# A change to a kernel

A Trainium2 kernel in raw Bass. Each change is traced through the code before it is run; then its result is given, and at the end why.

## The inputs

The reference program's inputs, by name, type and shape:

~~~text
x: float32 [32, 128, 512]
ctx_512: float32 [32, 128, 128]
g_xattn: float32 [1]
g_ffn: float32 [1]
L0_ffn_Wg1: float32 [8, 512]
L0_ffn_Wg2: float32 [8, 8]
L0_ffn_Wup: float32 [8, 256, 512]
L0_ffn_bup: float32 [8, 256]
L0_ffn_Wdown: float32 [8, 512, 256]
L0_ffn_bdown: float32 [8, 512]
~~~

## The kernel

This version passes the check below. Parts that the changes do not touch are left out, as marked.

~~~python
import concourse.bass as bass
from concourse import mybir
from contextlib import ExitStack
F32 = mybir.dt.float32
F32R = mybir.dt.float32r
BF16 = mybir.dt.bfloat16
I32 = mybir.dt.int32
U32 = mybir.dt.uint32
ALU = mybir.AluOpType
ACT = mybir.ActivationFunctionType
X_AXIS = mybir.AxisListType.X
P = 128
B, S, D = 32, 128, 512
KV, G, HD = 8, 4, 16
H = KV * G
E, HE = 8, 256
DC, HC = D // P, HE // P
PAIRS = KV // 2
ROWS32 = 2 * HD
HALF = G * P
SEG = tuple(range(10, B + 1, 2))
GAP = SEG[1] - SEG[0]
LEVELS = len(SEG)
STAGES = LEVELS + 1
GROUPS = STAGES * E
KNOWN = 4
SURE = (KNOWN + 1) * E
PAIR = 2 * E
PAD = 64
REGION = B * S + P
ROWS = E * REGION
TILES = 2 * B + E - 1
EARLY = 2 * SEG[0] - (E - 1)
MIDDLE = 2 * SEG[KNOWN - 1]
PARTS = ((0, MIDDLE), (MIDDLE, TILES))
LATE = B - 4
WCHUNK = 512
WCOLS = E * (DC * HE + HC * D)
DOWN0 = E * DC * HE
EPS = 1e-5
TAB0 = 24
SPIN_FIRST = 10
SPIN_NEXT = 4
UP = 12582912.0
O_LOAD, O_NORM, O_S, O_ST, O_OUT, O_GATE, O_ROUTE, O_SLOT = range(8)
STEPS = B + O_SLOT
SOLO = B - 1 + O_GATE
YRING = 5
RRING = 5
LAG = 9
RING = 4
LOADS = 4
def valid(b, n=B):
    return not isinstance(b, int) or 0 <= b < n
def wait(eng, sem, value):
    if not isinstance(value, int) or value > 0:
        eng.wait_ge(sem, value)
def pipeline(step, steps, unroll):
    for s in range(steps):
        step(s, s % unroll)
def tiles_through(n):
    return 2 * n + E - 1
def level_of(m):
    return next(n for n in SEG if m < n)
def beside(s, j):
    return j % 2 == 1 and (s == O_S or (s == O_ST and j < 2))
def mix_steps():
    out, at = [], 0
    for m in range(B):
        at = max(at, 10 * (tiles_through(level_of(m)) + LAG))
        out.append(at // 10)
        at += 14
    return out
MIX = mix_steps()
TSTEPS = MIX[-1] + 8
def mixed_at(s):
    return [m for m in range(B) if MIX[m] == s]
def block_kernel(nc, x_d, ctx_d, gx_d, gf_d, wg1_d, wg2_d, w_d, bup_d, bdn_d, out_d):
    slots_d = nc.dram_tensor("slots", (ROWS, D), F32, kind="Internal").ap()
    y_d = nc.dram_tensor("expert_out", (TILES * P, D), F32, kind="Internal").ap()
    x2_d = nc.dram_tensor("x2_scratch", (B, S, D), F32, kind="Internal").ap()
    top = ExitStack()
    with top:
        def sb(name, shape, dt, stack=top):
            return stack.enter_context(nc.sbuf_tensor(name, shape, dt))
        def sem(name):
            return top.enter_context(nc.semaphore(name))
# ... lines 88 to 101 left out
        z_s = [sb(f"z_s{i}", [P, D], F32, p12) for i in range(RING)]
# ... lines 103 to 129 left out
        before = sb("before", [P, P], BF16, p1)
# ... lines 131 to 165 left out
        p1.close()
        p2 = ExitStack()
        bup = sb("bup", [P, E * HE], F32, p2)
        zh = [sb(f"zh{i}", [P, D], F32R, p2) for i in range(2)]
        zl = [sb(f"zl{i}", [P, D], F32R, p2) for i in range(2)]
        u_sb = [sb(f"u_sb{i}", [P, HE], F32, p2) for i in range(2)]
        t_sb = [sb(f"t_sb{i}", [P, HE], F32, p2) for i in range(2)]
        hh = [sb(f"hh{i}", [P, HE], F32R, p2) for i in range(2)]
        hl = [sb(f"hl{i}", [P, HE], F32R, p2) for i in range(2)]
        y_sb = [sb(f"y_sb{i}", [P, D], F32, p2) for i in range(2)]
        bdn = sb("bdn", [P, E * D], F32, p2)
        r_in = [sb("r_in0", [P, D], F32, p2)]
        pt = ExitStack()
        low = sb("low", [P, GROUPS], F32, pt)
        from_slot = sb("from_slot", [P, LEVELS * PAIR], F32, pt)
        back = sb("back", [P, LEVELS * PAIR], F32, pt)
        back_by = sb("back_by", [P, LEVELS * PAIR], F32, pt)
        shift = sb("shift", [P, 2 * B], F32, pt)
        newest = [sb(f"newest{i}", [P, PAD + GROUPS], F32, pt) for i in range(2)]
        cells = sb("cells", [P, (LEVELS - 1) * 2 * GAP * PAIR], F32, pt)
        pt.close()
        r_in += [sb(f"r_in{i}", [P, D], F32, p2) for i in range(1, RRING)]
        y1 = [sb(f"y1_{i}", [P, D], F32, p2) for i in range(YRING)]
        y2 = [sb(f"y2_{i}", [P, D], F32, p2) for i in range(YRING)]
        p2.close()
        p12.close()
        s_ps = top.enter_context(nc.psum_tensor("s_ps", [P, 2 * HALF], F32))
        st_ps = top.enter_context(nc.psum_tensor("st_ps", [P, 2 * HALF], F32))
        bank_q, bank_a, bank_b, bank_c = (top.enter_context(nc.psum_tensor(f"bank_{n}", [P, 512], F32)) for n in "qabc")
        bank = [s_ps[:, 0:512], s_ps[:, 512:1024], st_ps[:, 0:512], st_ps[:, 512:1024],
                bank_q[:, :], bank_a[:, :], bank_b[:, :], bank_c[:, :]]
        const_ready = sem("const_ready")
        const_dma = sem("const_dma")
        gate_ready, spin_ready = sem("gate_ready"), sem("spin_ready")
        x_loaded = [sem(f"x_loaded{i}") for i in range(2)]
        c_loaded = [sem(f"c_loaded{i}") for i in range(2)]
        res_loaded = [sem(f"res_loaded{i}") for i in range(2)]
        w_loaded = sem("w_loaded")
        w_hi_done, w_lo_done = sem("w_hi_done"), sem("w_lo_done")
        n_stats, n_mv, n_ve, n_rs, n_done = (sem(f"n_{n}") for n in ("stats", "mv", "ve", "rs", "done"))
# ... lines 206 to 210 left out
        exp_done = [sem(f"exp_done{i}") for i in range(2)]
        pv_done, o_copied, on_done = sem("pv_done"), sem("o_copied"), sem("on_done")
        rden_done, att_done, res_done = (sem(n) for n in ("rden_done", "att_done", "res_done"))
        res_stored = [sem(f"res_stored{i}") for i in range(2)]
# ... lines 215 to 217 left out
            sem(n) for n in ("zt_done", "zt_copied", "lg1_done", "th_done", "lg2_done", "lg_copied"))
        top_done, idx_done, idxf_done, masks_done, m12_done, gap_done = (
            sem(n) for n in ("top_done", "idx_done", "idxf_done", "masks_done", "m12_done", "gap_done"))
        rank_done, pos_done, run_done, slot_done, sloti_done, slotall_done = (
            sem(n) for n in ("rank_done", "pos_done", "run_done", "slot_done", "sloti_done", "slotall_done"))
        scattered = [sem(f"scattered{i}") for i in range(RING)]
        bup_loaded, bdn_loaded, late_half, late_done = (
            sem(n) for n in ("bup_loaded", "bdn_loaded", "late_half", "late_done"))
        tab_step, zero_done, ends_done, pads_done, exp2_done, coef_step, rows_done = (
            sem(n) for n in ("tab_step", "zero_done", "ends_done", "pads_done", "exp2_done", "coef_step", "rows_done"))
        tab_in = [sem(f"tab_in{i}") for i in range(2)]
        tile_loaded = [sem(f"tile_loaded{i}") for i in range(RING)]
        ft_done, zh_done, zl_done, up_done, u_done, tanh_done, h_done = (
            sem(n) for n in ("ft_done", "zh_done", "zl_done", "up_done", "u_done", "tanh_done", "h_done"))
        ht_done, hh_done, hl_done, dn_done, y_done = (sem(n) for n in ("ht_done", "hh_done", "hl_done", "dn_done", "y_done"))
        y_stored = [sem(f"y_stored{i}") for i in range(2)]
        held = [sem(f"held{i}") for i in range(1)]
        y1_loaded = [sem(f"y1_loaded{i}") for i in range(YRING)]
        y2_loaded = [sem(f"y2_loaded{i}") for i in range(YRING)]
        r_loaded = [sem(f"r_loaded{i}") for i in range(RRING)]
        mix1, scaled, mix2 = sem("mix1"), sem("scaled"), sem("mix2")
        stored = [sem(f"stored{i}") for i in range(RRING)]
        def expert_of(eng, t):
            return eng.value_load(tab_e[0:1, bass.ds(t, 1)], min_val=0, max_val=E - 1)
        block = top.enter_context(nc.Block())
        def ring2(b, p, per=16):
            return (b - p) * (per // 2) + per
        def ring4(b, q, per):
            return (b - q) * (per // 4) + per
        def scattered_all(eng):
            for b in range(B - RING, B):
                eng.wait_ge(scattered[b % RING], ring4(b, b % RING, 32))
        @block.sync
        def _(sp):
            def first_tiles():
                for b in range(SEG[0] - RING, SEG[0]):
                    sp.wait_ge(scattered[b % RING], ring4(b, b % RING, 32))
                sp.wait_ge(tab_in[0], 32)
                for t in range(RING):
                    row = sp.value_load(tab_r[0:1, t:t + 1], min_val=0, max_val=ROWS - P)
                    sp.dma_start(z_s[t][:, :], slots_d[bass.ds(row, P), :]).then_inc(tile_loaded[t], 16)
            def step(s, u):
                if s == SOLO:
                    sp.wait_ge(pv_done, 2 * B)
                    sp.wait_ge(on_done, 2 * B)
                    sp.dma_start(bdn[:, :], bdn_d.to_broadcast([P, E * D])).then_inc(bdn_loaded, 16)
                b, p = s - O_LOAD, (u - O_LOAD) % 2
                if valid(b):
                    wait(sp, n_done, b - 1)
                    sp.dma_start(x_in[p][:, :], x_d[bass.ds(b, 1), :, :].rearrange("a s d -> (a s) d")).then_inc(x_loaded[p], 16)
                    wait(sp, kt_done, b - 1)
                    wait(sp, v_done, b - 1)
                    sp.dma_start(c_in[p][:, :], ctx_d[bass.ds(b, 1), :, :].rearrange("a s d -> (a s) d")).then_inc(c_loaded[p], 16)
                b, p = s - O_OUT, (u - O_OUT) % 2
                if valid(b):
                    wait(sp, z_done, b - 1)
                    wait(sp, res_stored[p], ring2(b - 2, p))
                    sp.dma_start(x_res[p][:, :], x_d[bass.ds(b, 1), :, :].rearrange("a s d -> (a s) d")).then_inc(res_loaded[p], 16)
                b = s - O_LOAD
                if valid(b):
                    wait(sp, w_lo_done, b)
                    sp.dma_start(wst[:, :], w_d[bass.ds(b, 1), :, :].rearrange("a p n -> (a p) n")).then_inc(w_loaded, 16)
                b, p = s - O_GATE, (u - O_GATE) % 2
                if valid(b):
                    sp.wait_ge(res_done, b + 1)
                    sp.dma_start(x2_d[bass.ds(b, 1), :, :].rearrange("a s d -> (a s) d"), x_res[p][:, :]).then_inc(res_stored[p], 16)
                if s == SOLO - 2:
                    sp.wait_ge(w_lo_done, B)
# ... lines 286 to 292 left out
            def load_residual(m):
                wait(sp, stored[m % RRING], 16 * (m // RRING))
                sp.dma_start(r_in[m % RRING][:, :], x2_d[m:m + 1, :, :].rearrange("a s d -> (a s) d")
                             ).then_inc(r_loaded[m % RRING], 16)
            def store_mixed(m):
                if m < LATE:
                    sp.wait_ge(mix2, m + 1)
                else:
                    sp.wait_ge(late_done, m - LATE + 1)
                sp.dma_start(out_d[m:m + 1, :, :].rearrange("a s d -> (a s) d"), r_in[m % RRING][:, :]
                             ).then_inc(stored[m % RRING], 16)
            def load_tile(n):
                sp.wait_ge(ft_done, n - RING + 1)
                row = sp.value_load(tab_r[0:1, n:n + 1], min_val=0, max_val=ROWS - P)
                sp.dma_start(z_s[n % RING][:, :], slots_d[bass.ds(row, P), :]).then_inc(tile_loaded[n % RING], 16)
            for n in range(RING, RING + 3):
                load_tile(n)
            for s in range(TSTEPS):
                t, p = s - 4, s % 2
                if valid(t, TILES):
                    sp.wait_ge(y_done, t + 1)
                    sp.dma_start(y_d[t * P:(t + 1) * P, :], y_sb[p][:, :]).then_inc(y_stored[p], 16)
                if s == EARLY - 3:
                    scattered_all(sp)
                    sp.wait_ge(pads_done, 16 * E)
                if 4 <= s < EARLY + RING - 3:
                    load_tile(s + 3)
                if s == 6:
                    sp.wait_ge(ends_done, 1)
                    sp.wait_ge(zero_done, 1)
                    _, found = nc.values_load_multi_w_load_instructions(
                        ends[0:1, :], engines=[mybir.EngineType.SP], min_val=0, max_val=ROWS - P,
                        skip_runtime_bounds_check_because="an expert's rows end within its region")
                if 6 <= s < 6 + E // 2:
                    for row in found[2 * (s - 6):2 * (s - 5)]:
                        sp.dma_start(slots_d[bass.ds(row, P), :], r_in[0][:, :]).then_inc(pads_done, 16)
                if 20 <= s < 20 + RRING:
                    if s == 20:
# ... lines 331 to 333 left out
                        for b in range(B - 2, B):
                            sp.wait_ge(res_stored[b % 2], ring2(b, b % 2))
                    load_residual(s - 20)
                for m in mixed_at(s - 3):
# ... lines 338 to 341 left out
            for q in range(RRING):
                sp.wait_ge(stored[q], 16 * len(range(q, B, RRING)))
        @block.gpsimd
        def _(pool):
            g = nc.gpsimd
            def hold(i, n):
                wait(pool, held[i], n)
                g.tensor_tensor(tock[:, i:i + 1], tick[:, :], tick[:, :], ALU.mult).then_inc(held[i], 1)
# ... lines 350 to 383 left out
            def step_of(ins):
                link[0] += 1
                ins.then_inc(tab_step, 1)
            def then(ins):
                step_of(ins)
                pool.wait_ge(tab_step, link[0])
            def tiles_up(caps, counts):
                then(g.tensor_scalar(caps, counts, 1.0 / P, 0.5 - 0.5 / P, ALU.mult, ALU.add))
                then(g.tensor_scalar(caps, caps, UP, None, ALU.add))
                then(g.tensor_scalar(caps, caps, -UP, None, ALU.add))
# ... lines 394 to 409 left out
            def add_up(t, n, down):
                while n > down:
                    n //= 2
                    then(g.tensor_tensor(t[..., 0:n], t[..., 0:n], t[..., n:2 * n], ALU.add))
            def sum_step(i, far, n):
                then(g.tensor_tensor(scan[1 - i][:, PAD:PAD + n], scan[i][:, PAD:PAD + n],
                                     scan[i][:, PAD - far:PAD + n - far], ALU.add))
            def highest_yet(a, b, pad, n, far):
                while far < n:
                    here, there = a[:, pad:pad + n], b[:, pad:pad + n]
                    then(g.tensor_tensor(there, a[:, pad - far:pad + n - far], here, ALU.subtract))
                    then(g.tensor_scalar(there, there, 0.0, None, ALU.max))
                    then(g.tensor_tensor(there, there, here, ALU.add))
                    a, b, far = b, a, 2 * far
                return a[:, pad:pad + n]
# ... lines 425 to 478 left out
            def by_stage(t, lo=0, hi=STAGES):
                return t[:, lo * E:hi * E].rearrange("p (j e) -> p j e", e=E)
            def bases(n):
                return filled[:, 0:E].unsqueeze(1).to_broadcast([P, n, E])
# ... lines 483 to 495 left out
            def pairs_of(t):
                return t[:, :].rearrange("p (j e c) -> p j e c", e=E, c=2)
            def ways_back():
                step_of(g.tensor_copy(pairs_of(from_slot)[:, :, :, 0], bases(LEVELS)))
                then(g.tensor_scalar(pairs_of(from_slot)[:, :, :, 1], by_stage(cap, 0, LEVELS), float(P), None, ALU.mult))
                step_of(g.tensor_copy(pairs_of(back)[:, :, :, 0], by_stage(low, 0, LEVELS)))
                step_of(g.tensor_copy(pairs_of(back)[:, :, :, 1], by_stage(row0, 1)))
                then(g.tensor_tensor(pairs_of(from_slot)[:, :, :, 1], pairs_of(from_slot)[:, :, :, 1], bases(LEVELS),
                                     ALU.add))
                then(g.tensor_tensor(back_by[:, 1:LEVELS * PAIR], back[:, 1:LEVELS * PAIR],
                                     back[:, 0:LEVELS * PAIR - 1], ALU.subtract))
                then(g.tensor_copy(back_by[:, :].rearrange("p (j c) -> p j c", c=PAIR)[:, :, 0],
                                   back[:, :].rearrange("p (j c) -> p j c", c=PAIR)[:, :, 0]))
            def rows_of(lo, hi):
                first, last = (SEG[lo - 1] if lo else 0), SEG[hi - 1]
                nj, each = hi - lo, 2 * (last - first) // (hi - lo)
                cols = slice(2 * first, 2 * last)
                c = cells[:, 0:nj * each * PAIR].rearrange("p (j n c) -> p j n c", j=nj, c=PAIR)
                def per_level(t):
                    return (t[:, lo * PAIR:hi * PAIR].rearrange("p (j c) -> p j c", c=PAIR).unsqueeze(2)
                            .to_broadcast([P, nj, each, PAIR]))
                then(g.tensor_tensor(
                    c, slot_all[:, cols].rearrange("p (j n) -> p j n", j=nj).unsqueeze(3).to_broadcast(
                        [P, nj, each, PAIR]), per_level(from_slot), ALU.subtract))
                then(g.tensor_scalar(c, c, 0.0, None, ALU.is_ge))
                then(g.tensor_tensor(c, c, per_level(back_by), ALU.mult))
                add_up(c, PAIR, 1)
                then(g.tensor_tensor(shift[:, cols].rearrange("p (j n) -> p j n", j=nj),
                                     slot_all[:, cols].rearrange("p (j n) -> p j n", j=nj), c[:, :, :, 0],
                                     ALU.subtract))
                g.tensor_copy(rows_all[:, cols], shift[:, cols]).then_inc(rows_done, 1)
            def step(s, u):
# ... lines 528 to 531 left out
                def weight_rest(b):
                    pool.wait_ge(w_hi_done, b + 1)
                    g.tensor_tensor(w_lo[:, bass.ds(b * WCHUNK, WCHUNK)], wst[:, :],
                                    w_hi[:, bass.ds(b * WCHUNK, WCHUNK)].bitcast(F32),
                                    ALU.subtract).then_inc(w_lo_done, 1)
                if valid(b1) and s > O_OUT:
                    pool.wait_ge(nm_lo, min(b3 + 1, B))
                    weight_rest(b1)
                if valid(b5):
                    pool.wait_ge(res_loaded[p5_], ring2(b5, p5_))
                    pool.wait_ge(att_done, 2 * b5 + 2)
                    g.tensor_tensor(x_res[p5_][:, :], x_res[p5_][:, :], z[q5][:, :], ALU.add).then_inc(res_done, 1)
# ... lines 544 to 565 left out
                if valid(b7):
                    pool.wait_ge(sloti_done, b7 + 1)
                    hold(0, b7)
                    for j in range(2):
                        g.indirect_dma_start(
                            out=slots_d, out_offset=bass.IndirectOffsetOnAxis(ap=slot_i[q7][:, j:j + 1], axis=0),
                            in_=z[q7][:, :], in_offset=None).then_inc(scattered[q7], 16)
                if s == SOLO:
                    pool.wait_ge(st_done[1], 2 * B)
                    pool.wait_ge(on_done, 2 * B)
                    g.memset(r_in[0][:, :], 0.0).then_inc(zero_done, 1)
            pipeline(step, STEPS, RING)
            pool.wait_ge(run_done, B)
            for n in range(11):
                table(1, n)
            pool.wait_ge(slotall_done, B)
            scattered_all(pool)
            for b in range(B - 2, B):
                pool.wait_ge(res_stored[b % 2], ring2(b, b % 2))
            newest_tiles()
            ways_back()
            rows_of(0, 1)
            rows_of(1, LEVELS)
            def stored_through(n):
                for p in range(2):
                    pool.wait_ge(y_stored[p], ring2(n - 1 - (n - 1 - p) % 2, p))
            def gather(m, n):
                for j, (y, done, read) in enumerate(((y2, y2_loaded, mix1), (y1, y1_loaded, mix2))):
                    if m - YRING < LATE:
                        wait(pool, read, m - YRING + 1)
                    else:
                        pool.wait_ge(late_done, m - YRING - LATE + 1)
                    g.indirect_dma_start(out=y[m % YRING][:, :], out_offset=None,
                                         in_=y_d[0:tiles_through(n) * P, :],
                                         in_offset=bass.IndirectOffsetOnAxis(
                                             ap=rows_all[:, 2 * m + 1 - j:2 * m + 2 - j], axis=0)
                                         ).then_inc(done[m % YRING], 16)
            for s in range(TSTEPS):
                for m in mixed_at(s - 2):
                    if m >= LATE:
                        continue
                    pool.wait_ge(r_loaded[m % RRING], 16 * (m // RRING + 1))
                    pool.wait_ge(mix1, m + 1)
                    pool.wait_ge(h_done, min(s - 1, TILES))
                    g.tensor_tensor(r_in[m % RRING][:, :], r_in[m % RRING][:, :], y1[m % YRING][:, :],
                                    ALU.add).then_inc(mix2, 1)
# ... lines 612 to 618 left out
        def _(act):
# ... lines 620 to 627 left out
            def gate_tanh(b):
                act.wait_ge(lg1_done, b + 1)
                wait(act, lg2_done, b)
                a.activation(th_sb[:, :], bank_c[0:E, S:2 * S], ACT.Tanh).then_inc(th_done, 1)
            def gate_rows(b):
                act.wait_ge(zt_done, b + 1)
                wait(act, lg1_done, b)
                a.activation(z_t[:, :], bank_c[:, :], ACT.Copy).then_inc(zt_copied, 1)
            def finished_rows(b, q, p):
                act.wait_ge(o_shift, b + 1)
                a.activation(z[q][:, :], x_res[p][:, :], ACT.Identity, bias=shift_o[:, 0:1],
                             scale=rs_o[:, 0:1]).then_inc(z_done, 1)
            def step(s, u):
# ... lines 641 to 645 left out
                def exps(b, half, i):
                    act.wait_ge(st_done[half], 2 * b + i + 1)
                    if i == 0:
                        wait(act, pv_done, 2 * b + half - 1)
                    out = probs[:, :].rearrange("t (h k j n) -> t h k j n", h=2, k=2, j=2)[:, half, :, i, :]
                    a.activation(out, st_ps[:, :].rearrange("t (k n) -> t k n", k=2), ACT.Exp,
                                 scale=HD ** -0.5).then_inc(exp_done[half], 1)
                def o_out(b, grp):
                    act.wait_ge(pv_done, 2 * b + grp + 1)
                    wait(act, on_done, 2 * b + grp)
                    a.activation(o_sb[:, :], bank_a[:, :], ACT.Copy).then_inc(o_copied, 1)
                def queries_and_keys():
                    act.wait_ge(kt_done, b1 + 1)
                    wait(act, st_done[1], 2 * (b1 - 4) + 2)
                    for i in range(2):
                        a.activation(k_t[r1][:, i * P:(i + 1) * P], bank_c[:, 0:P], ACT.Copy,
                                     scale=parity[:, i:i + 1]).then_inc(kt_copied, 1)
                    act.wait_ge(qt_done, b1 + 1)
                    a.activation(q_t[r1][:, :], bank_q[:, :], ACT.Copy).then_inc(qt_copied, 1)
                def weight_chunk():
                    if valid(s):
                        act.wait_ge(w_loaded, 16 * (s + 1))
                        a.activation(w_hi[:, bass.ds(s * WCHUNK, WCHUNK)], wst[:, :],
                                     ACT.Copy).then_inc(w_hi_done, 1)
# ... lines 670 to 685 left out
                if valid(b1):
                    act.wait_ge(c_loaded[p1_], ring2(b1, p1_))
                    wait(act, pv_done, 2 * (b1 - 3))
                    a.activation(v_aug[r1][:, :].rearrange("p (k c) -> p k c", c=32)[:, :, 0:HD],
                                 c_in[p1_][:, :].rearrange("p (k d) -> p k d", d=HD), ACT.Copy,
# ... lines 691 to 707 left out
            def hidden(t):
                p = t % 2
                act.wait_ge(ht_done, t + 1)
                wait(act, dn_done, t - 1)
                a.activation(hh[p][:, :], bank[4 + p][:, 0:HE], ACT.Copy).then_inc(hh_done, 1)
            def tile_rows(t):
                p = t % 2
                act.wait_ge(ft_done, t + 1)
                wait(act, up_done, t - 1)
                a.activation(zh[p][:, :], bank[p][:, :], ACT.Copy).then_inc(zh_done, 1)
                n = t + RING
                if n < TILES:
# ... lines 720 to 729 left out
            def tile_tanh(t):
                p = t % 2
                act.wait_ge(u_done, t + 1)
                wait(act, ht_done, t - 1)
                a.activation(t_sb[p][:, :], u_sb[p][:, :], ACT.Tanh, scale=0.5).then_inc(tanh_done, 1)
# ... lines 735 to 778 left out
        def _(dve):
            v = nc.vector
            def constants():
                dve.wait_ge(const_ready, 20)
                dve.wait_ge(parity_done, 2)
                v.tensor_reduce(parity[:, 1:2], tooth[:, :], X_AXIS, ALU.add).then_inc(parity_done, 1)
                dve.wait_ge(parity_done, 3)
                v.tensor_scalar(parity[:, 0:1], parity[:, 1:2], -1.0, 1.0, ALU.mult, ALU.add).then_inc(parity_done, 1)
                dve.wait_ge(parity_done, 4)
                for i in range(2):
                    v.tensor_copy(pick[i][:, :], parity[:, i:i + 1].to_broadcast([P, P])).then_inc(pick_done, 1)
            def weights_sum(b, grp):
                o = bank_b[:, :].rearrange("p (g k c) -> p g k c", g=G, c=32)
                dve.wait_ge(on_done, 2 * b + grp + 1)
                v.reciprocal(rden[:, :].rearrange("p (g k) -> p g k", g=G), o[:, :, :, HD]).then_inc(rden_done, 1)
            def attend(b, q, grp):
                o = bank_b[:, :].rearrange("p (g k c) -> p g k c", g=G, c=32)
                dve.wait_ge(rden_done, 2 * b + grp + 1)
                if grp == 0:
                    wait(dve, scattered[q], ring4(b - RING, q, 32))
                v.tensor_tensor(
                    z[q][:, :].rearrange("p (k g d) -> p g k d", g=G, d=HD)[:, :, 4 * grp:4 * grp + 4, :],
                    o[:, :, :, 0:HD],
                    rden[:, :].rearrange("p (g k) -> p g k", g=G).unsqueeze(3).to_broadcast([P, G, 4, HD]),
                    ALU.mult).then_inc(att_done, 1)
            link = [0]
            def then(ins):
                link[0] += 1
                ins.then_inc(coef_step, 1)
                dve.wait_ge(coef_step, link[0])
            def weights_of_choices(n):
                if n == 0:
                    dve.wait_ge(exp2_done, 1)
                    then(v.tensor_scalar(coef[0][:, :], egap[:, :], 1.0, None, ALU.add))
                if n == 1:
                    then(v.reciprocal(coef[0][:, :], coef[0][:, :]))
                if n == 2:
                    dve.wait_ge(gate_ready, 1)
                    then(v.tensor_scalar(coef[0][:, :], coef[0][:, :], gates[:, 1:2], None, ALU.mult))
                if n == 3:
                    v.tensor_tensor(coef[1][:, :], coef[0][:, :], egap[:, :], ALU.mult).then_inc(coef_step, 1)
            def both_masks(b, p):
                dve.wait_ge(masks_done, 2 * b + 2)
                v.tensor_tensor(m12[p][:, :], m1[p][:, :], m2[p][:, :], ALU.add).then_inc(m12_done, 1)
            def place(b, counts):
                dve.wait_ge(rank_done, b + 1)
                wait(dve, run_done, b)
                v.tensor_tensor(pos[:, :], counts[:, 0:E], filled[:, bass.ds(b * E, E)], ALU.add).then_inc(pos_done, 1)
                v.tensor_tensor(filled[:, bass.ds(b * E + E, E)], filled[:, bass.ds(b * E, E)],
                                counts[:, E:2 * E], ALU.add).then_inc(run_done, 1)
            def slots(b, p):
                dve.wait_ge(pos_done, b + 1)
                v.tensor_tensor_reduce(out=junk[:, 0:E], in0=m1[p][:, :], in1=pos[:, :], scale=1.0,
                                       scalar=0.0, op0=ALU.mult, op1=ALU.add,
                                       accum_out=slot_f[:, 0:1]).then_inc(slot_done, 1)
                v.tensor_tensor_reduce(out=junk[:, E:2 * E], in0=m2[p][:, :], in1=pos[:, :], scale=1.0,
                                       scalar=0.0, op0=ALU.mult, op1=ALU.add,
                                       accum_out=slot_f[:, 1:2]).then_inc(slot_done, 1)
            def slots_out(b, q):
                dve.wait_ge(slot_done, 2 * b + 2)
                v.tensor_copy(slot_i[q][:, :], slot_f[:, :]).then_inc(sloti_done, 1)
                v.tensor_copy(slot_all[:, bass.ds(b * 2, 2)], slot_f[:, :]).then_inc(slotall_done, 1)
            def logits(b, p, sums):
                dve.wait_ge(lg2_done, b + 1)
                v.tensor_copy(lg_sb[p][:, :], sums[:, 0:E]).then_inc(lg_copied, 1)
            def highest(b, p):
                dve.wait_ge(lg_copied, b + 1)
                v.max(top8[:, :], lg_sb[p][:, :]).then_inc(top_done, 1)
            def choices(b, p):
                dve.wait_ge(top_done, b + 1)
                v.tensor_scalar(gap_all[:, bass.ds(b, 1)], top8[:, 1:2], top8[:, 0:1], None,
                                ALU.subtract).then_inc(gap_done, 1)
                v.max_index(idx8[:, :], top8[:, :], lg_sb[p][:, :]).then_inc(idx_done, 1)
            def choices_out(b):
                dve.wait_ge(idx_done, b + 1)
                v.tensor_copy(idxf[:, :], idx8[:, 0:2]).then_inc(idxf_done, 1)
            def masks(b, p):
                dve.wait_ge(idxf_done, b + 1)
                v.tensor_scalar(m1[p][:, :], e_no[:, :], idxf[:, 0:1], None,
                                ALU.is_equal).then_inc(masks_done, 1)
                v.tensor_scalar(m2[p][:, :], e_no[:, :], idxf[:, 1:2], None,
                                ALU.is_equal).then_inc(masks_done, 1)
            def step(s, u):
# ... lines 862 to 869 left out
                def maxima(j):
                    half, i = j // 2, j % 2
                    src = st_ps if beside(s, j) else s_ps
                    dve.wait_ge(s_done, 4 * b2 + j + 1)
                    out = (nmax[p2_][:, :].rearrange("s (g k) -> s g k", g=G)[:, 2 * i:2 * i + 2, 4 * half:4 * half + 4]
                           .rearrange("s g (r c) -> s r g c", r=2))
                    v.tensor_reduce(out, src[:, :].rearrange("s (r g c t) -> s r g c t", r=2, g=2, c=2),
                                    X_AXIS, ALU.max, negate=True).then_inc(max_done, 1)
                def statistics():
                    dve.wait_ge(x_loaded[p0_], ring2(b0, p0_))
                    wait(dve, n_mv, b0)
                    v.bn_stats(st_n[:, :], x_in[p0_][:, :]).then_inc(n_stats, 1)
                    dve.wait_ge(n_stats, b0 + 1)
                    v.bn_aggr(mv_n[p0_][:, :], st_n[:, :]).then_inc(n_mv, 1)
# ... lines 884 to 905 left out
                if valid(b1):
                    dve.wait_ge(n_rs, b1 + 1)
                    wait(dve, qt_done, b1)
                    v.tensor_scalar(q_perm[:, :].rearrange("s (g k d) -> s k g d", g=G, d=HD),
                                    x_in[p1_][:, :].rearrange("s (k g d) -> s k g d", g=G, d=HD),
                                    mv_n[p1_][:, 0:1], rs_n[p1_][:, :], ALU.subtract, ALU.mult).then_inc(n_done, 1)
                if valid(b2):
                    maxima(1)
                if valid(b0) and s <= O_ST:
                    statistics()
                if valid(b7):
                    choices(b7, p7_)
                if valid(b7):
                    choices_out(b7)
                if valid(b7):
                    masks(b7, p7_)
                if valid(b5):
                    dve.wait_ge(res_done, b5 + 1)
                    v.bn_stats(st_o[:, :], x_res[p5_][:, :]).then_inc(o_stats, 1)
                if valid(b7):
                    both_masks(b7, p7_)
                if valid(b5):
                    dve.wait_ge(o_stats, b5 + 1)
                    wait(dve, o_shift, b5)
                    v.bn_aggr(mv_o[:, :], st_o[:, :]).then_inc(o_mv, 1)
                if valid(b2):
                    maxima(2)
                if valid(b7):
                    place(b7, bank_a)
                if valid(b4):
                    weights_sum(b4, 0)
                if valid(b7):
                    slots(b7, p7_)
                if valid(b4):
                    attend(b4, q4, 0)
                if valid(b7):
                    slots_out(b7, q7)
                if valid(b2):
                    maxima(3)
            pipeline(step, SOLO, RING)
            expert = {}
            def experts(t):
                if valid(t, TILES) and t not in expert:
                    dve.wait_ge(tab_in[0 if t < MIDDLE else 1], 32)
                    last = min(t + LOADS, MIDDLE if t < MIDDLE else TILES)
                    _, found = nc.values_load_multi_w_load_instructions(
                        tab_e[0:1, t:last], engines=[mybir.EngineType.DVE], min_val=0, max_val=E - 1,
                        skip_runtime_bounds_check_because="an entry counts the true ones of E comparisons, less one")
                    expert.update(zip(range(t, last), found))
            def hidden_rest(t):
                p = t % 2
                dve.wait_ge(hh_done, t + 1)
                wait(dve, dn_done, t - 1)
                v.tensor_tensor(hl[p][:, :], bank[4 + p][:, 0:HE], hh[p][:, :].bitcast(F32),
                                ALU.subtract).then_inc(hl_done, 1)
            def rows_rest(t):
                p = t % 2
                dve.wait_ge(zh_done, t + 1)
                wait(dve, up_done, t - 1)
                v.tensor_tensor(zl[p][:, :], bank[p][:, :], zh[p][:, :].bitcast(F32),
                                ALU.subtract).then_inc(zl_done, 1)
            def biased(t):
                p = t % 2
                if t == 0:
                    dve.wait_ge(bup_loaded, 16)
                dve.wait_ge(up_done, t + 1)
                wait(dve, tanh_done, t - 1)
                v.tensor_tensor(u_sb[p][:, :], bank[2 + p][:, 0:HE], bup[:, bass.ds(expert[t] * HE, HE)],
                                ALU.add).then_inc(u_done, 1)
            def out_rows(t):
                p = t % 2
                if t == 0:
                    dve.wait_ge(bdn_loaded, 16)
                dve.wait_ge(dn_done, t + 1)
                wait(dve, y_stored[p], ring2(t - 2, p))
                v.scalar_tensor_tensor(y_sb[p][:, :], bank[4 + p][:, :], 0.5, bdn[:, bass.ds(expert[t] * D, D)],
                                       ALU.mult, ALU.add).then_inc(y_done, 1)
            def gated(t):
                p = t % 2
                dve.wait_ge(tanh_done, t + 1)
                wait(dve, ht_done, t - 1)
                v.scalar_tensor_tensor(t_sb[p][:, :], t_sb[p][:, :], 1.0, u_sb[p][:, :], ALU.add,
                                       ALU.mult).then_inc(h_done, 1)
            def mixed_late(m):
                i, y, r = m - LATE, m % YRING, m % RRING
                dve.wait_ge(r_loaded[r], 16 * (m // RRING + 1))
                dve.wait_ge(y2_loaded[y], 16 * (m // YRING + 1))
                v.scalar_tensor_tensor(r_in[r][:, :], y2[y][:, :], coef[1][:, m:m + 1], r_in[r][:, :],
                                       ALU.mult, ALU.add).then_inc(late_half, 1)
                dve.wait_ge(late_half, i + 1)
                dve.wait_ge(y1_loaded[y], 16 * (m // YRING + 1))
                v.scalar_tensor_tensor(r_in[r][:, :], y1[y][:, :], coef[0][:, m:m + 1], r_in[r][:, :],
                                       ALU.mult, ALU.add).then_inc(late_done, 1)
            def tile_step(s):
                if valid(s - 3, TILES):
                    hidden_rest(s - 3)
                if valid(s - 1, TILES):
                    rows_rest(s - 1)
                if valid(s - 2, TILES):
                    biased(s - 2)
                if valid(s - 4, TILES):
# ... lines 1007 to 1084 left out
        def _(pe):
            t_ = nc.tensor
            def turn_over(n):
                for _ in range(n):
                    t_.matmul(bank_a[:, :], spin[:, 0:P], spin[:, :], start=True, stop=True)
# ... lines 1090 to 1093 left out
            def gate_first(b, half):
                if b == 0 and half == 0:
                    pe.wait_ge(const_dma, 64)
                if half == 0:
                    pe.wait_ge(zt_copied, b + 1)
                tokens = slice(half * S // 2, (half + 1) * S // 2)
                for c in range(DC):
                    last = t_.matmul(bank_c[0:E, S:2 * S][:, tokens], wg1[:, c * E:(c + 1) * E],
                                     z_t[:, P * c:P * c + P][:, tokens], start=(c == 0), stop=(c == DC - 1))
                if half == 1:
                    last.then_inc(lg1_done, 1)
            def gate_second(b, sums):
                pe.wait_ge(th_done, b + 1)
                t_.matmul(sums[:, 0:E], th_sb[:, :], wg2[:, :], start=True, stop=True).then_inc(lg2_done, 1)
            def rank(b, p, counts):
                pe.wait_ge(m12_done, b + 1)
                t_.matmul(counts[:, 0:E], before[:, :], m12[p][:, :], start=True, stop=True)
                t_.matmul(counts[:, E:2 * E], ones_b[:, :], m12[p][:, :], start=True,
                          stop=True).then_inc(rank_done, 1)
            def rows_back(b, grp):
                pe.wait_ge(o_copied, 2 * b + grp + 1)
                for g_ in range(G):
                    last = t_.transpose(bank_b[:, P * g_:P * g_ + P], o_sb[:, S * g_:S * g_ + S], ident_f[:, :])
                last.then_inc(on_done, 1)
            def gate_rows(q):
                for c in range(DC):
                    last = t_.transpose(bank_c[:, P * c:P * c + P], z[q][:, P * c:P * c + P], ident_f[:, :])
                last.then_inc(zt_done, 1)
            def step(s, u):
# ... lines 1123 to 1129 left out
                def weighted_sum(b, r, grp):
                    pe.wait_ge(exp_done[grp], 2 * b + 2)
                    pe.wait_ge(v_done, b + 1)
                    wait(pe, o_copied, 2 * b + grp)
                    for j in range(4):
                        k = 4 * grp + j
                        last = t_.matmul(bank_a[32 * j:32 * j + 32, :], v_aug[r][:, 32 * k:32 * k + 32],
                                         probs[:, k * G * S:(k + 1) * G * S], start=True, stop=True,
                                         tile_position=(0, 32 * j))
                    last.then_inc(pv_done, 1)
                def scores(j):
                    half, i = j // 2, j % 2
                    b, r, p = (b4, r4, p4_) if half == 0 else (b3, r3, p3_)
                    over = 1 - half
                    out = st_ps if beside(s, j) else s_ps
                    def part(gg):
                        for rr in range(2):
                            row, g_ = ROWS32 * (2 * half + rr), 2 * i + gg
                            last = t_.matmul(out[:, HALF * rr + 2 * P * gg:HALF * rr + 2 * P * (gg + 1)],
                                             q_t[r2][row:row + ROWS32, P * g_:P * (g_ + 1)],
                                             k_t[r2][row:row + ROWS32, :], start=True, stop=True,
                                             tile_position=(row, 0))
                        return last
                    if valid(b2):
                        if j == 0:
                            pe.wait_ge(qt_copied, b2 + 1)
                            pe.wait_ge(kt_copied, 2 * b2 + 2)
                        two = s == O_S or (s == O_ST and j < 3)
                        wait(pe, max_done, 4 * b2 + j - (1 if two else 0))
                        part(0)
                    if valid(b):
                        if s == O_ST and j == 2:
                            pe.wait_ge(max_done, 4 * b2 + 2)
                        if i == 1:
                            pe.wait_ge(exp_done[over], 2 * b + 1)
                        elif over == 1:
                            pe.wait_ge(exp_done[0], 2 * b + 2)
                        elif valid(b - 1):
                            pe.wait_ge(exp_done[1], 2 * b)
                        if over == 0 and i == 0:
                            pe.wait_ge(nmt_copied, b + 1)
                        for rr in range(2):
                            row = ROWS32 * (2 * over + rr)
                            t_.matmul(st_ps[:, HALF * rr:HALF * (rr + 1)],
                                      k_t[r][row:row + ROWS32, P * i:P * (i + 1)],
                                      q_t[r][row:row + ROWS32, :], start=True, stop=False, tile_position=(row, 0))
                    if valid(b2):
                        part(1).then_inc(s_done, 1)
                    if valid(b):
                        for rr in range(2):
                            row = ROWS32 * (2 * over + rr)
                            last = t_.matmul(st_ps[:, HALF * rr:HALF * (rr + 1)], pick[i][row:row + ROWS32, :],
                                             nm_t[p][row:row + ROWS32, :], start=False, stop=True,
                                             tile_position=(row, 0))
                        last.then_inc(st_done[over], 1)
                scores(0)
                if valid(b7):
                    pe.wait_ge(o_copied, 2 * b5 + 2)
                    gate_second(b7, bank_a)
                if s == O_ST:
# ... lines 1190 to 1193 left out
                if valid(b6):
                    pe.wait_ge(z_done, b6 + 1)
                    pe.wait_ge(kt_copied, 2 * b2 + 2 if valid(b2) else 2 * B)
                    wait(pe, th_done, b6)
                    gate_rows(q6)
                if valid(b3):
                    pe.wait_ge(nm_lo, b3 + 1)
                    pe.wait_ge(qt_copied, b2 + 1 if valid(b2) else B)
                    for g_ in range(G):
                        last = t_.transpose(bank_q[:, :].bitcast(BF16)[:, P * g_:P * g_ + P],
                                            nm_parts[:, P * g_:P * g_ + P], ident_b[:, :])
                    last.then_inc(nmt_done, 1)
                scores(1)
                if O_S <= s < O_OUT:
                    turn_over(SPIN_NEXT // 2)
                if valid(b4):
                    if valid(b7):
                        pe.wait_ge(lg_copied, b7 + 1)
                    weighted_sum(b4, r4, 0)
                if valid(b6):
                    gate_first(b6, 0)
                scores(2)
                if valid(b7):
                    pe.wait_ge(o_copied, 2 * b4 + 1)
                    rank(b7, p7_, bank_a)
                if valid(b4):
                    if valid(b5):
                        pe.wait_ge(att_done, 2 * b5 + 2)
                    rows_back(b4, 0)
                if valid(b1):
                    pe.wait_ge(c_loaded[p1_], ring2(b1, p1_))
                    if valid(b6):
                        pe.wait_ge(zt_copied, b6 + 1)
                    elif valid(b2):
                        pe.wait_ge(kt_copied, 2 * b2 + 2)
                    t_.transpose(bank_c[:, 0:P], c_in[p1_][:, :], ident_f[:, :]).then_inc(kt_done, 1)
                    pe.wait_ge(n_done, b1 + 1)
                    if valid(b3):
                        pe.wait_ge(nmt_copied, b3 + 1)
                    elif valid(b2):
                        pe.wait_ge(qt_copied, b2 + 1)
                    for g_ in range(G):
                        last = t_.transpose(bank_q[:, P * g_:P * g_ + P], q_perm[:, P * g_:P * g_ + P], ident_f[:, :])
                    last.then_inc(qt_done, 1)
                    if s == O_NORM:
                        turn_over(SPIN_NEXT)
                    elif s == O_ST:
                        turn_over(SPIN_NEXT // 2)
                scores(3)
                if s == O_ST:
                    turn_over(SPIN_NEXT)
                if valid(b4):
                    if valid(b7):
                        pe.wait_ge(run_done, b7 + 1)
                    weighted_sum(b4, r4, 1)
                if valid(b6):
                    if valid(b1):
                        pe.wait_ge(kt_copied, 2 * b1 + 2)
                    gate_first(b6, 1)
            pipeline(step, SOLO, RING)
            expert = {}
            def tile_rows(t):
                p, r = t % 2, t % RING
                pe.wait_ge(tile_loaded[r], ring4(t, r, 16))
                for c in range(DC):
                    last = t_.transpose(bank[p][:, P * c:P * c + P], z_s[r][:, P * c:P * c + P], ident_f[:, :])
                last.then_inc(ft_done, 1)
            def hidden(t):
                p = t % 2
                pe.wait_ge(h_done, t + 1)
                wait(pe, y_done, t - 1)
                for c in range(HC):
                    last = t_.transpose(bank[4 + p][:, P * c:P * c + P], t_sb[p][:, P * c:P * c + P], ident_f[:, :])
                last.then_inc(ht_done, 1)
            def up(t):
                p = t % 2
                pe.wait_ge(zl_done, t + 1)
                o = bank[2 + p][:, 0:HE]
                for c in range(DC):
                    cols = bass.ds(expert[t] * (DC * HE) + c * HE, HE)
                    t_.matmul(o, zh[p][:, P * c:P * c + P], w_hi[:, cols], start=(c == 0), stop=False)
                    t_.matmul(o, zh[p][:, P * c:P * c + P], w_lo[:, cols], start=False, stop=False)
                    last = t_.matmul(o, zl[p][:, P * c:P * c + P], w_hi[:, cols], start=False, stop=(c == DC - 1))
                last.then_inc(up_done, 1)
            def down(t):
                p = t % 2
                pe.wait_ge(hl_done, t + 1)
                o = bank[4 + p][:, :]
                for c in range(HC):
                    cols = bass.ds(expert[t] * (HC * D) + (DOWN0 + c * D), D)
                    t_.matmul(o, hh[p][:, P * c:P * c + P], w_hi[:, cols], start=(c == 0), stop=False)
                    t_.matmul(o, hh[p][:, P * c:P * c + P], w_lo[:, cols], start=False, stop=False)
                    last = t_.matmul(o, hl[p][:, P * c:P * c + P], w_hi[:, cols], start=False, stop=(c == HC - 1))
                last.then_inc(dn_done, 1)
            def experts(t):
                if valid(t, TILES):
                    if t == MIDDLE:
                        pe.wait_ge(tab_in[1], 32)
                    expert[t] = expert_of(pe, t)
            def tile_step(s):
                experts(s - 2)
                if valid(s - 1, TILES):
                    tile_rows(s - 1)
                if valid(s - 3, TILES):
                    hidden(s - 3)
                if valid(s - 2, TILES):
                    up(s - 2)
                if valid(s - 3, TILES):
                    down(s - 3)
# ... lines 1303 to 1350 left out
_INS = ["x", "ctx_512", "g_xattn", "g_ffn", "wg1", "wg2", "w", "bup", "bdn"]
def kernel(x, ctx_512, g_xattn, g_ffn, L0_ffn_Wg1, L0_ffn_Wg2, L0_ffn_Wup, L0_ffn_bup, L0_ffn_Wdown, L0_ffn_bdown):
# ... lines 1353 to 1369 left out
    for name in _INS:
        a = np.ascontiguousarray(data[name])
        arrays[f"in_{name}"] = a
        args.append(nc.dram_tensor(f"in_{name}", a.shape, mybir.dt.from_np(a.dtype), kind="ExternalInput").ap())
    out = nc.dram_tensor("out", (B, S, D), F32, kind="ExternalOutput").ap()
# ... lines 1375 to 1378 left out
~~~

## The check

Each version is built for the chip and then run in the instruction-level simulator with its race detector on. The run must end, and the outputs must be finite and agree with the reference within bounds. A version can fail by a data race, a semaphore race, a deadlock, NaN or inf, wrong values, a read of memory that it has not written, or a refusal by the build. The simulator fills memory that was never written with NaN and refuses most reads of bytes that still belong to an earlier tile.

## Change 1, to the kernel above

~~~diff
--- before.py
+++ after.py
@@ -34,6 +34,8 @@
 MIDDLE = 2 * SEG[KNOWN - 1]
 PARTS = ((0, MIDDLE), (MIDDLE, TILES))
 LATE = B - 4
+YBUF = 3
+OWN = TILES - 2
 WCHUNK = 512
 WCOLS = E * (DC * HE + HC * D)
 DOWN0 = E * DC * HE
@@ -187,6 +189,7 @@
         r_in += [sb(f"r_in{i}", [P, D], F32, p2) for i in range(1, RRING)]
         y1 = [sb(f"y1_{i}", [P, D], F32, p2) for i in range(YRING)]
         y2 = [sb(f"y2_{i}", [P, D], F32, p2) for i in range(YRING)]
+        y_sb += [sb(f"y_sb{i}", [P, D], F32, p2) for i in range(2, YBUF)]
         p2.close()
         p12.close()
         s_ps = top.enter_context(nc.psum_tensor("s_ps", [P, 2 * HALF], F32))
@@ -230,7 +233,7 @@
         ft_done, zh_done, zl_done, up_done, u_done, tanh_done, h_done = (
             sem(n) for n in ("ft_done", "zh_done", "zl_done", "up_done", "u_done", "tanh_done", "h_done"))
         ht_done, hh_done, hl_done, dn_done, y_done = (sem(n) for n in ("ht_done", "hh_done", "hl_done", "dn_done", "y_done"))
-        y_stored = [sem(f"y_stored{i}") for i in range(2)]
+        y_stored = [sem(f"y_stored{i}") for i in range(YBUF)]
         held = [sem(f"held{i}") for i in range(1)]
         y1_loaded = [sem(f"y1_loaded{i}") for i in range(YRING)]
         y2_loaded = [sem(f"y2_loaded{i}") for i in range(YRING)]
@@ -239,6 +242,8 @@
         stored = [sem(f"stored{i}") for i in range(RRING)]
         def expert_of(eng, t):
             return eng.value_load(tab_e[0:1, bass.ds(t, 1)], min_val=0, max_val=E - 1)
+        def out_of(t):
+            return y_sb[t % YBUF] if t < OWN else z_s[(t + 1) % RING]
         block = top.enter_context(nc.Block())
         def ring2(b, p, per=16):
             return (b - p) * (per // 2) + per
@@ -308,10 +313,10 @@
             for n in range(RING, RING + 3):
                 load_tile(n)
             for s in range(TSTEPS):
-                t, p = s - 4, s % 2
+                t = s - 4
                 if valid(t, TILES):
                     sp.wait_ge(y_done, t + 1)
-                    sp.dma_start(y_d[t * P:(t + 1) * P, :], y_sb[p][:, :]).then_inc(y_stored[p], 16)
+                    sp.dma_start(y_d[t * P:(t + 1) * P, :], out_of(t)[:, :]).then_inc(y_stored[t % YBUF], 16)
                 if s == EARLY - 3:
                     scattered_all(sp)
                     sp.wait_ge(pads_done, 16 * E)
@@ -587,8 +592,8 @@
             rows_of(0, 1)
             rows_of(1, LEVELS)
             def stored_through(n):
-                for p in range(2):
-                    pool.wait_ge(y_stored[p], ring2(n - 1 - (n - 1 - p) % 2, p))
+                for q in range(YBUF):
+                    pool.wait_ge(y_stored[q], 16 * len(range(q, n, YBUF)))
             def gather(m, n):
                 for j, (y, done, read) in enumerate(((y2, y2_loaded, mix1), (y1, y1_loaded, mix2))):
                     if m - YRING < LATE:
@@ -930,10 +935,10 @@
                     v.bn_aggr(mv_o[:, :], st_o[:, :]).then_inc(o_mv, 1)
                 if valid(b2):
                     maxima(2)
+                if valid(b4):
+                    weights_sum(b4, 0)
                 if valid(b7):
                     place(b7, bank_a)
-                if valid(b4):
-                    weights_sum(b4, 0)
                 if valid(b7):
                     slots(b7, p7_)
                 if valid(b4):
@@ -977,8 +982,9 @@
                 if t == 0:
                     dve.wait_ge(bdn_loaded, 16)
                 dve.wait_ge(dn_done, t + 1)
-                wait(dve, y_stored[p], ring2(t - 2, p))
-                v.scalar_tensor_tensor(y_sb[p][:, :], bank[4 + p][:, :], 0.5, bdn[:, bass.ds(expert[t] * D, D)],
+                if YBUF <= t < OWN:
+                    dve.wait_ge(y_stored[t % YBUF], 16 * (t // YBUF))
+                v.scalar_tensor_tensor(out_of(t)[:, :], bank[4 + p][:, :], 0.5, bdn[:, bass.ds(expert[t] * D, D)],
                                        ALU.mult, ALU.add).then_inc(y_done, 1)
             def gated(t):
                 p = t % 2
@@ -1213,13 +1219,12 @@
                 if valid(b6):
                     gate_first(b6, 0)
                 scores(2)
-                if valid(b7):
-                    pe.wait_ge(o_copied, 2 * b4 + 1)
-                    rank(b7, p7_, bank_a)
                 if valid(b4):
                     if valid(b5):
                         pe.wait_ge(att_done, 2 * b5 + 2)
                     rows_back(b4, 0)
+                if valid(b7) and not valid(b1):
+                    rank(b7, p7_, bank_a)
                 if valid(b1):
                     pe.wait_ge(c_loaded[p1_], ring2(b1, p1_))
                     if valid(b6):
@@ -1227,6 +1232,8 @@
                     elif valid(b2):
                         pe.wait_ge(kt_copied, 2 * b2 + 2)
                     t_.transpose(bank_c[:, 0:P], c_in[p1_][:, :], ident_f[:, :]).then_inc(kt_done, 1)
+                    if valid(b7):
+                        rank(b7, p7_, bank_a)
                     pe.wait_ge(n_done, b1 + 1)
                     if valid(b3):
                         pe.wait_ge(nmt_copied, b3 + 1)
~~~

### Trace

1. Hunks in order.
   - Constants `YBUF = 3`, `OWN = TILES - 2`. `TILES` = 2·32+8−1 = 71, so `OWN` = 69.
   - A third `y_sb` tile is allocated in `p2`, after `y2`.
   - `y_stored` grows from 2 to 3 semaphores.
   - `out_of(t)` is `y_sb[t % 3]` for t < 69, and `z_s[(t + 1) % 4]` for 69 and 70.
   - SP stores from `out_of(t)` and increments `y_stored[t % 3]`.
   - Pool's `stored_through` counts three semaphores.
   - DVE step: `weights_sum(b4, 0)` moves ahead of `place(b7, bank_a)`.
   - DVE `out_rows`: the wait holds only for `YBUF <= t < OWN`, and the write goes to `out_of(t)`.
   - PE step: `rank` moves behind `rows_back(b4, 0)`, or behind the `c_in` transpose, and loses `o_copied >= 2*b4+1`.

2. Space and bytes of the new tile. `p2` offsets: bup 8192, zh/zl 8192, u/t/hh/hl 8192, two y_sb 4096, bdn 16384, five r_in 10240, y1 and y2 20480; the sum is 75776. The new tile takes 75776 to 77824. `pt` holds 1784 floats, 7136 bytes, from the end of `r_in0` at 49152, so it ends at 56288, below the new tile. The total cannot be formed, as most of the outer allocations are left out; growth is 2 KiB. Which `p1` tensor, if any, lies under those bytes is left out too. The first write is `out_rows(2)`, earlier than the first use of y1 or y2, so this stays open.

3. Do the z_s outputs overwrite a live tile? `out_of(69)` = `z_s[70 % 4]` = `z_s[2]`, the slot of tile 70. `out_of(70)` = `z_s[71 % 4]` = `z_s[3]`, the slot of tile 67. PE reads tile 70 in `tile_rows(70)` at its step 71 and runs `down(69)` at step 72. DVE `rows_rest(70)` runs at DVE step 71 and waits `zh_done >= 71`, which ACT raises only after `ft_done >= 71`. `out_rows(69)` comes at DVE step 73. The read of tile 70 is therefore complete. Tile 67 was read earlier still, and a load of slot 3 for tile 71 is excluded: SP's printed loads end far earlier and ACT's are guarded by `n < TILES`. The shape [P, D] F32 matches `y_sb`. The reuse closes.

4. Ordinary reuse of `y_sb`. For t = 3: wait `y_stored[0] >= 16`, the store of tile 0. For t = 27: wait `y_stored[0] >= 144`, tiles 0 to 24, nine stores. For t = 68: wait `y_stored[2] >= 352`, tiles 2 to 65, 22 stores. Each threshold is the full count of all earlier stores from that buffer. Data is safe for t < 69.

5. PE order. Does `rank` overwrite bank_a while ACT copies it? With b7 valid inside `SOLO` = 36 steps, s is 7 to 35, so b4 is 3 to 31 and valid. `rows_back(b4, 0)` begins with `pe.wait_ge(o_copied, 2 * b + grp + 1)`, the same threshold as the removed wait, and precedes `rank`. `weighted_sum(b4, r4, 1)` still waits `run_done >= b7+1`. `rank` is issued exactly once: inside the b1 branch for s up to 32, outside for 33 to 35. Closed.

6. Deadlock between DVE and PE? DVE now waits on_done, then rank_done; PE now issues rows_back, then rank, so both orders agree. `rows_back` needs `att_done >= 2*b5+2`; that attend is not among the printed calls after `maxima(1)`, and lines 884 to 905 are left out. It must precede `weights_sum(b4, 0)` anyway, since `rden` is one buffer. `rank` now stands behind `c_loaded` and `zt_copied >= b6+1`. The latter was already required by `gate_first(b6, 0)` before `scores(2)`; the former is loaded by SP in step s−1, which needs kt, v and n counts of earlier batches. `m12_done` comes from `both_masks`, ahead of `maxima(2)`. No cycle is visible.

7. DVE hazards of the swap: `weights_sum` reads bank_b after on_done, `place` reads bank_a after rank_done, `slots` waits pos_done, `attend` waits rden_done. Each chain keeps its wait.

8. Counts of `stored_through`. The old expression gives 16 times the number of tiles below n of one parity, so n is a tile count. For n = 71: q0 has 24 stores, 384; q1 has 24, 384; q2 has 23, 368. All stores are covered. The call itself is in left-out lines, but `gather` reads `y_d[0:tiles_through(n) * P]`, so the levels give 27, 31, ..., 67, 71.

9. Can a wait on one `y_stored` be met by different increments? A store may join a semaphore safely if the previous store on it is known complete. For t < 69 the `out_rows` wait proves that before `y_done` lets SP issue the next store. For t = 69 the wait is skipped. It would have been `y_stored[0] >= 368`, the completion of tile 66's store. SP then needs only `y_done >= 70`. Stores 66 and 69 can both be in flight on `y_stored[0]`.

10. Does anyone wait on the value between? For n = 67, q = 0: `len(range(0, 67, 3))` = 23, tiles 0 to 66, so Pool waits for 368. `MIX[28]` = 76 (max of 752 and 760), with level 30 and 67 tiles, while SP issues store 69 at its step 73. Pool's wait is not ordered before that issue. Starting from 352, increments of 69 can fill the count to 368 while 66 is incomplete. The DMA page of the Trainium skill warns of just this: two DMAs in flight sharing one semaphore let the later one's engine completions satisfy the earlier threshold, and one issuing queue gives no completion order.

11. Is there another order? Between SP steps 70 and 73, `store_mixed` handles m with MIX 68 to 70, such as m = 23 (682 gives 68) and m = 24 (696 gives 69). Their levels are 24 and 26, so their gathers needed at most 59 tiles and say nothing of tile 66. `out_rows(67)` and `out_rows(68)` wait on semaphores 1 and 2. No printed wait closes it.

12. The twin case: tiles 67 and 70 share `y_stored[1]`. For n = 67, q = 1 the wait is 352, tiles 1 to 64, which `out_rows(67)` already proved; the next wait is 384, all of them. That one closes.

13. Weighing. The reorders on PE and DVE close, and the z_s reuse is ordered. The bytes under the third `y_sb` tile stay open as a possible data race. The definite fault is Pool's wait for 368 on `y_stored[0]`, which stores 66 and 69 can both feed with nothing ordering them. Such an unordered increment exists on every schedule, even if timing usually lands the stores in order. The forecast is a semaphore race; a pass would need the left-out Pool lines to avoid that wait.

Verdict before the run: it fails with a semaphore race (chance of passing: 17 in 100).

### Result

The version failed with a semaphore race.

~~~text
SemaphoreRace: SP (I-1002) increments semaphore 200:y_stored0 from 368 to 384 and is not ordered after Pool (I-2554)'s wait for it >= 368, which can be met by SP (I-986) (incremented it to 368) and also by this update: on hardware the wait may pass after either.
~~~

## Trying a fix

Steps 9 and 10 found it: SP (I-1002) is store 69, raising y_stored0 from 368 to 384; SP (I-986) is store 66, reaching 368; Pool (I-2554) is the wait of `stored_through(67)`. The fix orders store 69 after store 66's completion.

~~~diff
--- before.py
+++ after.py
@@ -317,4 +317,6 @@
                 if valid(t, TILES):
                     sp.wait_ge(y_done, t + 1)
+                    if t >= OWN:
+                        sp.wait_ge(y_stored[t % YBUF], 16 * (t // YBUF))
                     sp.dma_start(y_d[t * P:(t + 1) * P, :], out_of(t)[:, :]).then_inc(y_stored[t % YBUF], 16)
                 if s == EARLY - 3:
~~~

SP now waits for 368 on `y_stored[0]` before store 69, so its increments follow all those that Pool's wait counts; tile 70 waits for 368 on `y_stored[1]`, stores 1 to 67. Both counts come from stores already issued, so no deadlock arises. DVE still skips the wait, and no bytes are added. The remaining risk is a hidden data race under the third `y_sb` tile, whose earlier owners, if any, are left out. A pass is likely. Chance of passing: 84 in 100.

The patched version passed the check.

The pass confirms that the wait for 368 before store 69 cures the race; the patched version was not run on a chip. That the wait belongs to `stored_through(67)` is likely, as the call is left out. The change survives, but store 69 can no longer overlap store 66, and SP's later work queues behind it. Tile 70's wait is more order than needed, since step 12's twin already closes. No run tested it alone.

## Why change 1 failed

An increment that a wait for at least a count did not count is safe when ordered after that wait, or after the increments that it counted; store 69 was ordered after neither. This is the race detector's rule, and the Trainium skill's DMA page gives the reason: engines finish independently, so a later DMA can fill an earlier count.

Before the change, `wait(dve, y_stored[p], ring2(t - 2, p))` ordered each store after its semaphore's previous one. A chip could gather rows of tile 66 not yet landed; not run.

The trace in hindsight. The forecast before the run was right. Steps 9 and 10 decided it. Step 2 is false in "the end of `r_in0` at 49152": the tensors before `r_in0` total 45056, so it ends at 47104 and `pt` ends at 54240, not 56288; the conclusion stands. Step 11 is false in "MIX 68 to 70": `mixed_at(s - 3)` between the stores at steps 70 and 73 covers 67 to 69; still only m = 23 and 24 of the two it names, so 59 tiles holds. Steps 5 and 6 rested on left-out batch offsets and `attend` lines. The patched version keeps the third `y_sb` tile and the reorders, so the race left open in step 2 was not found by the checker there.

To carry over. When a buffer change drops the wait that paced a DMA ring, check whether the exempt transfers still increment the ring's semaphore, and whether any waiter uses a partial count that their increments could fill.
